# A change to a kernel

A Trainium2 kernel in raw Bass for eight cores. Each change is traced through the code before it is run; then its result is given, and at the end why.

## The inputs

From the reference program:

~~~python
kernel_name = 'mk_prb_d1_jaxref_1024_3d6b6d'
def setup_inputs(seed: int = 0):
    np.random.seed(seed)
    _w = jnp.asarray
    def _L0_attn_setup():
        import jax, jax.numpy as jnp
        import numpy as np
        D_K = 128
        key = jax.random.key(seed)
        ks = jax.random.split(key, 5)
        B, T, D = (4, 2048, 1024)
        scale = 0.02
        return {'x': jax.random.normal(ks[0], (B, T, D), dtype=jnp.float32), 'Wq': jax.random.normal(ks[1], (D, D_K), dtype=jnp.float32) * scale, 'Wk': jax.random.normal(ks[2], (D, D_K), dtype=jnp.float32) * scale, 'Wv': jax.random.normal(ks[3], (D, D_K), dtype=jnp.float32) * scale, 'Wo': jax.random.normal(ks[4], (D_K, D), dtype=jnp.float32) * scale}
    _L0_attn_in = _L0_attn_setup()
    def _L0_ffn_setup():
        import jax, jax.numpy as jnp
        import numpy as np
        B, S, D_MODEL, D_FF = (4, 2048, 1024, 4096)
        def _quantum_transform(hidden, theta, w_real, w_imag):
            imag = w_imag * jnp.sin(theta + hidden * 0.1)
            quantum_phase = jnp.cos(theta) * w_real + jnp.sin(theta) * w_imag
            return hidden + quantum_phase * imag * 0.1
        key = jax.random.key(seed)
        ks = jax.random.split(key, 8)
        return {'x': jax.random.normal(ks[0], (B, S, D_MODEL), dtype=jnp.float32), 'W1': jax.random.normal(ks[1], (D_MODEL, D_FF), dtype=jnp.float32) * (1.0 / np.sqrt(D_MODEL)), 'b1': jnp.zeros((D_FF,), dtype=jnp.float32), 'quantum_phases': jax.random.normal(ks[2], (D_FF,), dtype=jnp.float32) * (2.0 * np.pi), 'quantum_weights_real': jax.random.normal(ks[3], (D_FF,), dtype=jnp.float32) * 0.1, 'quantum_weights_imag': jax.random.normal(ks[4], (D_FF,), dtype=jnp.float32) * 0.1, 'W2': jax.random.normal(ks[5], (D_FF, D_MODEL), dtype=jnp.float32) * (1.0 / np.sqrt(D_FF)), 'b2': jnp.zeros((D_MODEL,), dtype=jnp.float32)}
    _L0_ffn_in = _L0_ffn_setup()
    _d = {
        "L0_attn_x": _L0_attn_in["x"],
        "L0_attn_Wq": _L0_attn_in["Wq"],
        "L0_attn_Wk": _L0_attn_in["Wk"],
        "L0_attn_Wv": _L0_attn_in["Wv"],
        "L0_attn_Wo": _L0_attn_in["Wo"],
        "L0_ffn_W1": _L0_ffn_in["W1"],
        "L0_ffn_b1": _L0_ffn_in["b1"],
        "L0_ffn_quantum_phases": _L0_ffn_in["quantum_phases"],
        "L0_ffn_quantum_weights_real": _L0_ffn_in["quantum_weights_real"],
        "L0_ffn_quantum_weights_imag": _L0_ffn_in["quantum_weights_imag"],
        "L0_ffn_W2": _L0_ffn_in["W2"],
        "L0_ffn_b2": _L0_ffn_in["b2"],
    }
    _x0 = _d["L0_attn_x"]
    _d["L0_attn_x"] = jax.random.normal(jax.random.fold_in(jax.random.key(seed), 1), (16, 2048, 1024), dtype=_x0.dtype)
    del _x0
    return _d
~~~

## The kernel

This version passes the check below.

~~~python
import math
import numpy as np
import ml_dtypes
from contextlib import ExitStack
import concourse.bass as bass
import concourse.mybir as mybir
from concourse.bass_utils import run_bass_kernel_spmd
F32 = mybir.dt.float32
BF16 = mybir.dt.bfloat16
AF = mybir.ActivationFunctionType
ALU = mybir.AluOpType
AX = mybir.AxisListType
NCORE = 8
T = 2048
D = 1024
DK = 128
DFF = 4096
NSEQ = 2
NTOK = NSEQ * T
NCD = D // 128
NCF = DFF // 128
GT = 256
NG = NTOK // GT
GPS = T // GT
QSCALE = float(DK) ** -0.5
LNEPS = 1e-5
LAG = 5
NRB = 12
XBAR = 3
XBAR_TILE = 5
WARM = 140
RELU_ACT = 16
HEAD = 2
NWIDE = 6
PIECES = (1,) * 20 + (2,) * 6
NPIECE = len(PIECES)
FIRST = [sum(PIECES[:p]) for p in range(NPIECE)]
PIECE_OF = [p for p in range(NPIECE) for _ in range(PIECES[p])]
MAGIC = 1.5 * 2.0 ** 23
PI_HI = 3.140625
PI_LO = math.pi - PI_HI
class Queue:
    def __init__(self, sem):
        self.sem = sem
        self.count = 0
        self.items = []
        self.passed = {}
    def after(self, *tokens):
        for tok in tokens:
            if tok is None:
                continue
            sem, value = tok
            if self.passed.get(sem.name, 0) >= value:
                continue
            self.passed[sem.name] = value
            self.items.append(lambda e, sem=sem, value=value: e.wait_ge(sem, value))
    def do(self, fn):
        self.items.append(fn)
    def mark(self, fn):
        self.count += 1
        self.items.append(lambda e: fn(e).then_inc(self.sem, 1))
        return (self.sem, self.count)
    def run(self, engine):
        for fn in self.items:
            fn(engine)
class Landing:
    def __init__(self, sem):
        self.sem = sem
        self.n = 0
    def start(self, queue, fn):
        self.n += 16
        queue.do(lambda e: fn(e).then_inc(self.sem, 16))
        return (self.sem, self.n)
def build_nc():
    nc = bass.Bass("TRN2", target_bir_lowering=False)
    def dram(name, shape, dt=F32, kind="ExternalInput"):
        return nc.dram_tensor(name, shape, dt, kind=kind).ap()
    x_in = dram("x", [NTOK, D])
    w1 = dram("w1", [D * DFF])
    w2 = dram("w2", [DFF * D])
    wqkv = dram("wqkv", [128, 3 * NCD * DK])
    wo = dram("wo", [DK, D])
    fpar = dram("fpar", [128, 4 * NCF + 8])
    b2rep = dram("b2rep", [128, D])
    maskd = dram("maskd", [128, 128], BF16)
    idn = dram("idn", [128, 128], BF16)
    out = dram("out", [NTOK, D], kind="ExternalOutput")
    with ExitStack() as ctx:
        def sbuf(name, shape, dt=F32):
            return ctx.enter_context(nc.sbuf_tensor(name, shape, dt))
        def psum(name, shape, dt=F32):
            return ctx.enter_context(nc.psum_tensor(name, shape, dt))
        def sem(name):
            return ctx.enter_context(nc.semaphore(name))
        W1_sb = sbuf("W1_sb", [128, NCD * DFF], BF16)
        W2_sb = sbuf("W2_sb", [128, NCF * D], BF16)
        Wqkv_sb = sbuf("Wqkv_sb", [128, 3 * NCD * DK], BF16)
        Wq_sb, Wk_sb, Wv_sb = (Wqkv_sb[:, i * NCD * DK:(i + 1) * NCD * DK]
                               for i in range(3))
        Wo_sb = sbuf("Wo_sb", [128, D], BF16)
        fp_sb = sbuf("fp_sb", [128, 4 * NCF + 8])
        fc_sb = fp_sb[:, 4 * NCF:4 * NCF + 8]
        Rp_sb = sbuf("Rp_sb", [128, NCF])
        ph_sb = sbuf("ph_sb", [128, NCF])
        idn_sb = sbuf("idn_sb", [128, 128], BF16)
        mask_sb = sbuf("mask_sb", [128, 128], BF16)
        X = [sbuf(f"X{i}", [128, D]) for i in range(5)]
        xn_tm = sbuf("xn_tm", [128, D], BF16)
        xn = [sbuf(f"xn{i}", [128, NCD * GT], BF16) for i in range(3)]
        Q_fm = sbuf("Q_fm", [128, GT], BF16)
        K_fm = sbuf("K_fm", [128, T], BF16)
        V_tm = sbuf("V_tm", [128, T], BF16)
        lg = sbuf("lg", [128, T])
        pr = sbuf("pr", [128, T], BF16)
        pT = sbuf("pT", [128, T], BF16)
        diag = sbuf("diag", [128, 128], BF16)
        o_fm = [sbuf(f"o_fm{i}", [128, GT], BF16) for i in range(2)]
        rb = [sbuf(f"rb{i}", [128, GT], BF16) for i in range(NRB)]
        ss = [sbuf(f"ss{i}", [128, GT], BF16) for i in range(2)]
        u2 = [sbuf(f"u2{i}", [128, GT]) for i in range(2)]
        bn = [sbuf(f"bn{i}", [128, 12]) for i in range(2)]
        mv = [sbuf(f"mv{i}", [128, 2]) for i in range(2)]
        rs = [sbuf(f"rs{i}", [128, 2]) for i in range(2)]
        mx = sbuf("mx", [128, 8])
        sm = [sbuf(f"sm{i}", [128, 2]) for i in range(2)]
        psO = [psum(f"psO{i}", [128, 512]) for i in range(4)]
        psW = [psum(f"psW{i}", [128, 512]) for i in range(2)]
        psA = [psum(f"psA{i}", [128, 512]) for i in range(2)]
        pe = Queue(sem("s_pe"))
        dve = Queue(sem("s_dve"))
        act = Queue(sem("s_act"))
        pool = Queue(sem("s_pool"))
        sp = Queue(sem("s_sp"))
        land = lambda name: Landing(sem(name))
        l_const = land("l_const")
        l_idn = land("l_idn")
        l_mask = land("l_mask")
        l_b2 = [land(f"l_b2_{i}") for i in range(5)]
        l_w1 = [land(f"l_w1_{i}") for i in range(NPIECE)]
        l_w2 = [land(f"l_w2_{i}") for i in range(NPIECE)]
        l_wqkv = land("l_wqkv")
        l_xt = land("l_xt")
        l_pt = land("l_pt")
        l_wo = land("l_wo")
        l_x = [land(f"l_x{i}") for i in range(5)]
        l_o = [[land(f"l_o{i}{h}") for h in range(2)] for i in range(5)]
        t_x = {}
        def load_x(tile, buf, *free):
            sp.after(*free)
            t_x[tile] = l_x[buf].start(sp, lambda e: e.dma_start(
                X[buf][:], x_in[tile * 128:(tile + 1) * 128, :]))
        t_const = l_const.start(sp, lambda e: e.dma_start(fp_sb[:], fpar))
        t_idn = l_idn.start(act, lambda e: e.dma_start(idn_sb[:], idn))
        for tile in range(4):
            load_x(tile, tile)
        t_mask = l_mask.start(sp, lambda e: e.dma_start(mask_sb[:], maskd))
        t_w1, t_w2 = {}, {}
        def load_w1(p):
            cols = NCD * PIECES[p] * 128
            src = w1[FIRST[p] * 128 * D:FIRST[p] * 128 * D + 128 * cols].rearrange(
                "(p c) -> p c", p=128)
            dst = W1_sb[:, FIRST[p] * D:FIRST[p] * D + cols]
            t_w1[p] = l_w1[p].start(pool, lambda e: e.dma_start(dst, src))
        def load_w2(p):
            cols = PIECES[p] * D
            src = w2[FIRST[p] * 128 * D:FIRST[p] * 128 * D + 128 * cols].rearrange(
                "(p c) -> p c", p=128)
            dst = W2_sb[:, FIRST[p] * D:FIRST[p] * D + cols]
            t_w2[p] = l_w2[p].start(pool, lambda e: e.dma_start(dst, src))
        def w1_block(c, k):
            p = PIECE_OF[c]
            at = FIRST[p] * D + (k * PIECES[p] + c - FIRST[p]) * 128
            return W1_sb[:, at:at + 128]
        t_ones = dve.mark(lambda e: e.memset(diag[:], 1.0))
        pe.after(t_ones)
        def idle_work(n):
            for _ in range(n):
                pe.do(lambda e: e.matmul(psO[3][:, 0:128], diag[:], diag[:], start=True,
                                         stop=True, skip_group_check=True))
        idle_work(WARM)
        b1c = fp_sb[:, 0:NCF]
        thc = fp_sb[:, NCF:2 * NCF]
        wrc = fp_sb[:, 2 * NCF:3 * NCF]
        wic = fp_sb[:, 3 * NCF:4 * NCF]
        tmp = [lg[:, i * NCF:(i + 1) * NCF] for i in range(6)]
        act.do(lambda e: e.preload_act_table_set("trig_and_small"))
        def angles():
            dve.after(t_const)
            k0 = dve.mark(lambda e: e.tensor_scalar(
                tmp[0], thc, 1.0 / math.pi, MAGIC, ALU.mult, ALU.add))
            dve.after(k0)
            k1 = dve.mark(lambda e: e.tensor_scalar(
                tmp[0], tmp[0], MAGIC, None, ALU.subtract))
            dve.after(k1)
            k2 = dve.mark(lambda e: e.scalar_tensor_tensor(
                tmp[1], tmp[0], -PI_HI, thc, ALU.mult, ALU.add))
            dve.after(k2)
            k3 = dve.mark(lambda e: e.scalar_tensor_tensor(
                tmp[1], tmp[0], -PI_LO, tmp[1], ALU.mult, ALU.add))
            act.after(k3)
            act.do(lambda e: e.activation(tmp[2], tmp[1], AF.Sin))
            t_sc = act.mark(lambda e: e.activation(
                tmp[3], tmp[1], AF.Sin, bias=fc_sb[:, 0:1]))
            return t_sc
        def phases(t_sc):
            dve.after(t_sc)
            k4 = dve.mark(lambda e: e.tensor_tensor(tmp[4], tmp[3], wrc, ALU.mult))
            k5 = dve.mark(lambda e: e.tensor_tensor(tmp[5], tmp[2], wic, ALU.mult))
            dve.after(k5)
            k6 = dve.mark(lambda e: e.tensor_tensor(tmp[4], tmp[4], tmp[5], ALU.add))
            dve.after(k6)
            t_rp = dve.mark(lambda e: e.scalar_tensor_tensor(
                Rp_sb[:], tmp[4], 0.1, wic, ALU.mult, ALU.mult))
            t_ph = dve.mark(lambda e: e.scalar_tensor_tensor(
                ph_sb[:], b1c, 0.1, tmp[1], ALU.mult, ALU.add))
            return t_rp, t_ph
        bank_no = [0]
        bank_free = [None, None]
        def take_bank():
            b = bank_no[0] % 2
            bank_no[0] += 1
            return b, bank_free[b]
        t_xn = {}
        xn_buf = [g % 3 for g in range(NG)]
        t_tm_free = {}
        f1_done = {}
        ln_ix = [0]
        def ln_stats(tile, buf):
            i = ln_ix[0] % 2
            ln_ix[0] += 1
            dve.after(t_x[tile])
            dve.do(lambda e: e.bn_stats(bn[i][:, 0:6], X[buf][:, 0:512]))
            t = dve.mark(lambda e: e.bn_stats(bn[i][:, 6:12], X[buf][:, 512:1024]))
            dve.after(t)
            t = dve.mark(lambda e: e.bn_aggr(mv[i][:], bn[i][:]))
            pool.after(t)
            t = pool.mark(lambda e: e.tensor_scalar(
                rs[i][:, 0:1], mv[i][:, 1:2], LNEPS, None, ALU.add))
            pool.after(t, t_const)
            t = pool.mark(lambda e: e.tensor_tensor(
                rs[i][:, 1:2], rs[i][:, 0:1], fc_sb[:, 1:2], ALU.pow))
            return i, t
        def ln_norm(buf, st, tm, tm_key):
            i, t = st
            dve.after(t, t_tm_free.get(tm_key))
            return dve.mark(lambda e: e.tensor_scalar(
                tm, X[buf][:], mv[i][:, 0:1], rs[i][:, 1:2],
                ALU.subtract, ALU.mult))
        def ln_transpose(tile, tm, tm_key, t_norm, copier):
            g, tt = divmod(tile, 2)
            b, free = take_bank()
            ps = psA[b][:].bitcast(BF16)
            pe.after(t_norm, t_idn, free)
            for k in range(NCD):
                fn = lambda e, k=k: e.transpose(
                    ps[:, k * 128:(k + 1) * 128], tm[:, k * 128:(k + 1) * 128],
                    idn_sb[:])
                if k < NCD - 1:
                    pe.do(fn)
            t = pe.mark(fn)
            t_tm_free[tm_key] = t
            copier.after(t, f1_done[g - 3] if g >= 3 else None)
            dst = xn[xn_buf[g]][:].rearrange("p (k n) -> p k n", k=NCD)[
                :, :, tt * 128:(tt + 1) * 128]
            src = ps.rearrange("p (k n) -> p k n", k=NCD)
            t_xn[g, tt] = bank_free[b] = copier.mark(
                (lambda e: e.copy(dst, src)) if copier is act else
                (lambda e: e.tensor_copy(dst, src)))
        def ln_move(tile, t_norm):
            g, tt = divmod(tile, 2)
            dst = xn[xn_buf[g]][:].rearrange("p (k n) -> p k n", k=NCD)[
                :, :, tt * 128:(tt + 1) * 128]
            sp.after(t_norm, f1_done[g - 3] if g >= 3 else None)
            t_xn[g, tt] = t_tm_free["tm"] = l_xt.start(
                sp, lambda e: e.dma_start_transpose(dst, xn_tm[:]))
        t_q, t_k, t_v = {}, {}, {}
        def qk(g):
            b, free = take_bank()
            xg = xn[xn_buf[g]]
            pe.after(t_xn[g, 0], t_xn[g, 1], t_wqkv, free)
            for col, w in ((0, Wq_sb), (GT, Wk_sb)):
                for k in range(NCD):
                    fn = lambda e, k=k, col=col, w=w: e.matmul(
                        psA[b][:, col:col + GT], w[:, k * DK:(k + 1) * DK],
                        xg[:, k * GT:(k + 1) * GT], start=(k == 0),
                        stop=(k == NCD - 1), skip_group_check=True)
                    if col == 0 or k < NCD - 1:
                        pe.do(fn)
            t = pe.mark(fn)
            pos = (g % GPS) * GT
            act.after(t)
            t_q[g] = act.mark(lambda e: e.activation(
                Q_fm[:], psA[b][:, 0:GT], AF.Copy, scale=QSCALE))
            t_k[g] = bank_free[b] = act.mark(lambda e: e.copy(
                K_fm[:, pos:pos + GT], psA[b][:, GT:2 * GT]))
        def vv(g):
            b, free = take_bank()
            xg = xn[xn_buf[g]]
            pe.after(t_wqkv, free)
            for tt in range(2):
                for k in range(NCD):
                    fn = lambda e, k=k, tt=tt: e.matmul(
                        psA[b][:, tt * 128:(tt + 1) * 128],
                        xg[:, k * GT + tt * 128:k * GT + (tt + 1) * 128],
                        Wv_sb[:, k * DK:(k + 1) * DK], start=(k == 0),
                        stop=(k == NCD - 1), skip_group_check=True)
                    if tt == 0 or k < NCD - 1:
                        pe.do(fn)
            t = pe.mark(fn)
            pos = (g % GPS) * GT
            act.after(t)
            t_v[g] = bank_free[b] = act.mark(lambda e: e.copy(
                V_tm[:, pos:pos + GT], psA[b][:, 0:GT]))
        state = {"exp": None, "pt": None, "pv": None}
        t_max, t_exp, t_diag, t_pt, t_o = {}, {}, {}, {}, {}
        wo_done = {}
        seg_w = lambda J, si: min((J % 16 + 1) * 128 - si * 512, 512)
        n_seg = lambda J: (J % 16) // 4 + 1
        def logits(J, si):
            g, half = divmod(J, 2)
            w = seg_w(J, si)
            last = si == n_seg(J) - 1
            b, free = take_bank()
            pe.after(t_q[g], t_k[g], free)
            t = pe.mark(lambda e: e.matmul(
                psA[b][:, 0:w], Q_fm[:, half * 128:(half + 1) * 128],
                K_fm[:, si * 512:si * 512 + w], start=True, stop=True,
                skip_group_check=True))
            dve.after(t, state["exp"])
            seen = w - 128 if last else w
            if seen:
                t = dve.mark(lambda e: e.tensor_scalar(
                    lg[:, si * 512:si * 512 + seen], psA[b][:, 0:seen], 1.0, None,
                    ALU.mult, ALU.max, accum_out=mx[:, si:si + 1]))
            if last:
                own = lg[:, si * 512 + seen:si * 512 + w]
                top = si + 1 if seen else si
                dve.after(t_mask)
                t = dve.mark(lambda e: e.tensor_tensor(
                    own, psA[b][:, seen:w], mask_sb[:], ALU.add))
                dve.after(t)
                t = dve.mark(lambda e: e.tensor_reduce(
                    mx[:, top:top + 1], own, AX.X, ALU.max))
                dve.after(t)
                t_max[J] = dve.mark(lambda e: e.tensor_reduce(
                    mx[:, 5:6], mx[:, 0:top + 1], AX.X, ALU.max, negate=True))
            bank_free[b] = t
        def expo(J):
            n = (J % 16 + 1) * 128
            act.do(lambda e: e.preload_act_table_set("exp_and_others"))
            act.after(t_max[J], state["pt"])
            state["exp"] = t_exp[J] = act.mark(lambda e: e.activation(
                pr[:, 0:n], lg[:, 0:n], AF.Exp, bias=mx[:, 5:6],
                accum_out=sm[J % 2][:, 0:1]))
            act.do(lambda e: e.preload_act_table_set("trig_and_small"))
            dve.after(t_exp[J])
            t = dve.mark(lambda e: e.reciprocal(sm[J % 2][:, 1:2], sm[J % 2][:, 0:1]))
            if J >= XBAR_TILE:
                dve.after(t)
                state["exp"] = t_diag[J] = dve.mark(lambda e: e.tensor_scalar(
                    pr[:, 0:n], pr[:, 0:n], sm[J % 2][:, 1:2], None, ALU.mult))
                return
            dve.after(t, state["pt"])
            t_diag[J] = dve.mark(lambda e: e.tensor_scalar(
                diag[:], idn_sb[:], sm[J % 2][:, 1:2], None, ALU.mult))
        def probs_move(J):
            n = (J % 16 + 1) * 128
            dst = pT[:, 0:n].rearrange("p (c q) -> p c q", q=128)
            sp.after(t_diag[J], state["pv"])
            state["pt"] = t_pt[J, n_seg(J) - 1] = l_pt.start(
                sp, lambda e: e.dma_start_transpose(dst, pr[:, 0:n]))
        def probs_t(J, si):
            w = seg_w(J, si)
            b, free = take_bank()
            pe.after(t_diag[J], free)
            for c in range(w // 128):
                fn = lambda e, c=c: e.matmul(
                    psA[b][:, c * 128:(c + 1) * 128],
                    pr[:, si * 512 + c * 128:si * 512 + (c + 1) * 128],
                    diag[:], start=True, stop=True, skip_group_check=True)
                if c < w // 128 - 1:
                    pe.do(fn)
            state["pt"] = t = pe.mark(fn)
            act.after(t)
            t_pt[J, si] = bank_free[b] = act.mark(lambda e: e.copy(
                pT[:, si * 512:si * 512 + w], psA[b][:, 0:w]))
        def weighted(J):
            g, half = divmod(J, 2)
            qi = J % 16
            b, free = take_bank()
            pe.after(t_pt[J, n_seg(J) - 1], t_v[g], free)
            for c in range(qi + 1):
                fn = lambda e, c=c: e.matmul(
                    psA[b][:, 0:128], V_tm[:, c * 128:(c + 1) * 128],
                    pT[:, c * 128:(c + 1) * 128], start=(c == 0),
                    stop=(c == qi), skip_group_check=True)
                if c < qi:
                    pe.do(fn)
            state["pv"] = t = pe.mark(fn)
            act.after(t, wo_done[g - 2] if g >= 2 else None)
            t_o[J] = bank_free[b] = act.mark(lambda e: e.copy(
                o_fm[g % 2][:, half * 128:(half + 1) * 128], psA[b][:, 0:128]))
        passes = [(g, a, b) for a, b in ((0, 6), (6, 12), (12, 18), (18, 25), (25, 32))
                  for g in range(2)]
        passes += [(g, 0, NCF) for g in range(2, NG)]
        units = [(0, c) for c in range(HEAD)]
        for c in range(NCF):
            units.append((1, c))
            if c + HEAD < NCF:
                units.append((0, c + HEAD))
        units += [(g, c) for g in range(2, NG) for c in range(NCF)]
        NU = len(units)
        unit_of = {units[u]: u for u in range(NU)}
        turns = [(unit_of[g, c], c == a, c == b - 1, b == NCF)
                 for g, a, b in passes for c in range(a, b)]
        wide = psW + psO
        wide_ss = [ss[0][:], ss[1][:]] + [
            lg[:, 1536 + 128 * i:1664 + 128 * i].bitcast(BF16) for i in range(NWIDE - 2)]
        rb_free = [(i, None) for i in range(NRB)]
        rb_of, rb_ix = {}, {}
        t_sin, t_stt, t_relu = {}, {}, {}
        bank_out = [None] * 4
        res = {}
        t_res = {}
        def f1(u):
            g, c = units[u]
            xg = xn[xn_buf[g]]
            bank = wide[u] if u < NWIDE else psW[u % 2]
            sines = wide_ss[u] if u < NWIDE else ss[u % 2][:]
            old = u - NWIDE if u < NWIDE + 2 else u - 2
            pe.after(t_w1[PIECE_OF[c]], t_xn[g, 0], t_xn[g, 1], t_stt.get(old))
            for k in range(NCD):
                fn = lambda e, k=k: e.matmul(
                    bank[:, 0:GT], w1_block(c, k), xg[:, k * GT:(k + 1) * GT],
                    start=(k == 0), stop=(k == NCD - 1), skip_group_check=True)
                if k < NCD - 1:
                    pe.do(fn)
            t = pe.mark(fn)
            f1_done[g] = t
            act.after(t, t_ph, t_stt.get(old))
            t_sin[u] = act.mark(lambda e: e.activation(
                sines, bank[:, 0:GT], AF.Sin, scale=0.1, bias=ph_sb[:, c:c + 1]))
            if u >= 1:
                relu(u - 1)
            dve.after(t_sin[u], t_rp, t_relu[u - 2] if 2 <= u < RELU_ACT + 2 else None)
            t_stt[u] = dve.mark(lambda e: e.scalar_tensor_tensor(
                u2[u % 2][:], sines, Rp_sb[:, c:c + 1],
                bank[:, 0:GT], ALU.mult, ALU.add))
        def on_act(u):
            return 4 <= u < RELU_ACT and u % 2 == 0
        def relu(u):
            c = units[u][1]
            i, free = rb_free.pop(0)
            rb_of[u] = rb[i]
            if on_act(u):
                act.after(t_stt[u], free)
                t_relu[u] = act.mark(lambda e: e.activation(
                    rb_of[u][:], u2[u % 2][:], AF.Relu, bias=b1c[:, c:c + 1]))
            else:
                dve.after(t_stt[u], free)
                t_relu[u] = dve.mark(lambda e: e.tensor_scalar(
                    rb_of[u][:], u2[u % 2][:], b1c[:, c:c + 1], 0.0,
                    ALU.add, ALU.max))
            rb_ix[u] = i
        def evict(g, i, done, final):
            tt, h = divmod(i, 2)
            xt = X[res[g][tt]]
            dve.after(done, t_res[g][tt] if final else None)
            partial[g, i] = bank_out[i] = dve.mark(lambda e: e.tensor_tensor(
                xt[:, h * 512:(h + 1) * 512], psO[i][:],
                xt[:, h * 512:(h + 1) * 512], ALU.add))
            return bank_out[i]
        def store(g, i, t):
            tt, h = divmod(i, 2)
            buf = res[g][tt]
            tile = 2 * g + tt
            sp.after(t)
            return l_o[buf][h].start(sp, lambda e: e.dma_start(
                out[tile * 128:(tile + 1) * 128, h * 512:(h + 1) * 512],
                X[buf][:, h * 512:(h + 1) * 512]))
        x_free = []
        partial = {}
        def wo_share(g):
            pe.after(t_wo, t_o[2 * g], t_o[2 * g + 1])
            for i in range(4):
                tt, h = divmod(i, 2)
                fn = lambda e, i=i, tt=tt, h=h: e.matmul(
                    psO[i][:], o_fm[g % 2][:, tt * 128:(tt + 1) * 128],
                    Wo_sb[:, h * 512:(h + 1) * 512], start=False,
                    stop=False, skip_group_check=True)
                if i < 3:
                    pe.do(fn)
            wo_done[g] = pe.mark(fn)
        def f2(ns):
            us = [turns[n][0] for n in ns]
            g = units[us[0]][0]
            first, last, final = turns[ns[0]][1], turns[ns[-1]][2], turns[ns[-1]][3]
            for u in us:
                pe.after(t_relu[u], t_w2[PIECE_OF[units[u][1]]])
            for i in range(4):
                tt, h = divmod(i, 2)
                if first:
                    pe.after(bank_out[i] if ns[0] else t_stt.get(2 + i))
                for u in us:
                    c = units[u][1]
                    fn = lambda e, i=i, tt=tt, h=h, u=u, c=c: e.matmul(
                        psO[i][:], rb_of[u][:, tt * 128:(tt + 1) * 128],
                        W2_sb[:, c * D + h * 512:c * D + (h + 1) * 512],
                        start=first and u == us[0], stop=last and u == us[-1],
                        skip_group_check=True)
                    if u == us[-1] and (last or i == 3):
                        done = pe.mark(fn)
                    else:
                        pe.do(fn)
                if last:
                    t = evict(g, i, done, final)
                    if final:
                        t = store(g, i, t)
                        if h == 1:
                            buf = res[g][tt]
                            x_free.append((buf, (
                                (l_o[buf][0].sem, l_o[buf][0].n), t)))
            for u in us:
                rb_free.append((rb_ix[u], done))
            for fn in after_turn.pop(ns[-1], []):
                fn()
        plan = {}
        after_turn = {}
        def at(slot, fn):
            plan.setdefault(slot, []).append(fn)
        ln_state = {}
        def take_x(tile):
            buf, free = x_free.pop(0)
            load_x(tile, buf, *free)
            return buf
        def plan_ln(g):
            base = 32 * (g - 2)
            a, b = 2 * g, 2 * g + 1
            def load(tile):
                ln_state[tile] = 4 if tile == 4 else take_x(tile)
            def stats(tile):
                ln_state[tile] = (ln_state[tile], ln_stats(tile, ln_state[tile]))
            def norm(tile):
                buf, st = ln_state[tile]
                t = ln_norm(buf, st, xn_tm[:], "tm")
                ln_state[tile] = t
                x_free.append((buf, (t,)))
            def trans(tile):
                if tile >= 2 * XBAR:
                    ln_move(tile, ln_state[tile])
                else:
                    ln_transpose(tile, xn_tm[:], "tm", ln_state[tile], dve)
            if a == 4:
                ln_state[a] = 4
            else:
                at(base + 6, lambda: load(a))
            sa, na, lb, ta, sb, nb, tb = {
                2: (21, 22, 23, 25, 30, 31, 33), 3: (12, 13, 15, 30, 20, 33, 34),
            }.get(g, (10, 15, 15, 18, 22, 26, 27))
            at(base + sa, lambda: stats(a))
            at(base + na, lambda: norm(a))
            at(base + lb, lambda: load(b))
            at(base + ta, lambda: trans(a))
            at(base + sb, lambda: stats(b))
            at(base + nb, lambda: norm(b))
            at(base + tb, lambda: trans(b))
        def usual_lag(slot):
            return 9 if slot < 62 else LAG
        lag = {}
        def plan_tile(J, l0, e0, t0, p0):
            for si in range(n_seg(J)):
                at(l0 + si, lambda si=si: logits(J, si))
                if J < XBAR_TILE:
                    at(t0 + 2 * (si // 2), lambda si=si: probs_t(J, si))
            at(e0, lambda: expo(J))
            if J >= XBAR_TILE:
                at(e0 + 1, lambda: probs_move(J))
            at(p0, lambda: weighted(J))
            for slot, less in ((2, 2), (3, 2), (4, 1), (5, 1)):
                lag[e0 + slot] = usual_lag(e0 + slot) - less
        def plan_att(g):
            base = 32 * (g - 1)
            a, b = 2 * g, 2 * g + 1
            q0 = base + (7 if g == 3 else 3)
            at(q0, lambda: qk(g))
            at(q0 + 1, lambda: vv(g))
            for si in range(n_seg(a)):
                at(q0 + 2 + si, lambda si=si: logits(a, si))
                at(base + (16, 18, 20, 21)[si], lambda si=si: logits(b, si))
            at(base + 10, lambda: expo(a))
            at(base + 22, lambda: expo(b))
            at(base + 11, lambda: probs_move(a))
            at(base + 26, lambda: weighted(a))
            at(base + 28, lambda: probs_move(b))
            at(base + 33, lambda: weighted(b))
            few = 2 if a % 16 >= 4 else 3
            for s, e, left in ((12, 14, few), (14, 17, 3), (17, 19, 4),
                               (24, 26, few), (26, 29, 3), (29, 33, 4)):
                for slot in range(base + s, base + e):
                    lag[slot] = left
        def plan_res(g):
            base = 32 * g
            def load(tt):
                res.setdefault(g, []).append(take_x(2 * g + tt))
            for tt in range(2):
                at(base + 16 + 2 * tt, lambda tt=tt: load(tt))
                at(base + 19 + 2 * tt, lambda tt=tt: add_b2(g, tt, t_x[2 * g + tt]))
            at(base + 14, lambda: wo_share(g))
        def add_b2(g, tt, *ready):
            buf = res[g][tt]
            pool.after(*ready)
            t = l_b2[buf].start(pool, lambda e: e.dma_start(
                X[buf][:], b2rep, accum_op=ALU.add))
            t_res.setdefault(g, []).append(t)
        tms = [(xn_tm[:], "tm"), (pr[:, 0:D], "p0"), (pr[:, D:2 * D], "p1"),
               (lg[:, 1024:1536].bitcast(BF16), "lg")]
        sts, norms = {}, {}
        def norm(tile):
            norms[tile] = ln_norm(tile, sts[tile], *tms[tile])
        def stats(tile):
            sts[tile] = ln_stats(tile, tile)
        t_sc = angles()
        pool.after(t_sc)
        for p in range(4):
            load_w1(p)
        stats(0)
        load_w1(4)
        t_rp, t_ph = phases(t_sc)
        stats(1)
        load_w1(5)
        load_w1(6)
        norm(0)
        norm(1)
        ln_transpose(0, *tms[0], norms[0], act)
        idle_work(8)
        ln_transpose(1, *tms[1], norms[1], act)
        idle_work(10)
        stats(2)
        stats(3)
        norm(2)
        norm(3)
        def load_all(*pieces):
            for which, p in pieces:
                (load_w1 if which == 1 else load_w2)(p)
        load_all((2, 0), (2, 1), (2, 2), (2, 3), (2, 4), (2, 5), (1, 7), (1, 8), (1, 9),
                 (1, 10))
        t_wqkv = l_wqkv.start(pool, lambda e: e.dma_start(Wqkv_sb[:], wqkv))
        load_all((1, 11), (2, 6), (2, 7), (1, 12), (2, 8), (2, 9), (2, 10), (2, 11),
                 (1, 13), (1, 14))
        t_wo = l_wo.start(pool, lambda e: e.dma_start(Wo_sb[:], wo))
        load_all((1, 15), (1, 16), (1, 17), (2, 12), (2, 13), (1, 18), (2, 14), (2, 15),
                 (2, 16), (2, 17), (1, 19), (1, 20), (1, 21), (2, 18), (2, 19), (1, 22),
                 (2, 20), (2, 21), (2, 22), (1, 23), (1, 24), (1, 25), (2, 23), (2, 24),
                 (2, 25))
        at(0, lambda: idle_work(8))
        for tile in (2, 3):
            at(1, lambda tile=tile: ln_transpose(tile, *tms[tile], norms[tile], act))
            at(1, lambda: idle_work(16))
        at(16, lambda: load_x(4, 4, t_stt[14]))
        def first_attention():
            state["exp"] = t_rp
            dve.after(t_tm_free["lg"], t_ph)
            state["pt"] = t_tm_free["p1"]
            act.after(t_tm_free["p0"])
        res[0], res[1] = [0, 1], [2, 3]
        turn_of = {p: sum(b - a for _, a, b in passes[:p]) for p in range(11)}
        for g, p in ((0, 6), (1, 7)):
            after_turn[turn_of[p] + 2] = [lambda g=g: wo_share(g)]
            after_turn[turn_of[p + 1] - 1] = [lambda g=g: [
                add_b2(g, tt, partial[g, 2 * tt], partial[g, 2 * tt + 1])
                for tt in range(2)]]
        for g, slot in ((0, 20), (1, 28), (2, 37)):
            at(slot, lambda g=g: qk(g))
            at(slot + 1, lambda g=g: vv(g))
        at(22, first_attention)
        plan_tile(0, 22, 23, 27, 29)
        plan_tile(1, 24, 27, 31, 32)
        plan_tile(2, 33, 34, 38, 39)
        plan_tile(3, 35, 38, 42, 43)
        plan_tile(4, 40, 43, 47, 50)
        plan_tile(5, 48, 54, 58, 62)
        for slot in range(64):
            lag.setdefault(slot, usual_lag(slot))
        for g in range(2, NG):
            plan_ln(g)
        for g in range(2, NG):
            if g >= 3:
                plan_att(g)
            plan_res(g)
        pass_end = [n for n in range(NU) if turns[n][2]]
        end_of = [min(e for e in pass_end if e >= n) for n in range(NU)]
        nxt = 0
        for slot in range(NU + 4):
            if slot < NU:
                f1(slot)
            elif slot == NU:
                relu(NU - 1)
            for fn in plan.pop(slot, []):
                fn()
            while nxt < NU and slot - nxt >= lag.get(slot, LAG):
                end = end_of[nxt]
                ns = [nxt] if nxt < end - 2 else list(range(nxt, end + 1))
                if len(ns) > 1 and slot < end + min(3, lag.get(slot, LAG)):
                    break
                assert all(turns[n][0] < slot for n in ns)
                f2(ns)
                nxt = ns[-1] + 1
        assert nxt == NU and not plan and not after_turn
        for buf in range(5):
            for h in range(2):
                if l_o[buf][h].n:
                    sp.after((l_o[buf][h].sem, l_o[buf][h].n))
        with nc.Block() as block:
            @block.sync
            def _(e):
                sp.run(e)
            @block.gpsimd
            def _(e):
                pool.run(e)
            @block.vector
            def _(e):
                dve.run(e)
            @block.scalar
            def _(e):
                act.run(e)
            @block.tensor
            def _(e):
                pe.run(e)
    return nc
def kernel(L0_attn_x, L0_attn_Wq, L0_attn_Wk, L0_attn_Wv, L0_attn_Wo,
           L0_ffn_W1, L0_ffn_b1, L0_ffn_quantum_phases,
           L0_ffn_quantum_weights_real, L0_ffn_quantum_weights_imag,
           L0_ffn_W2, L0_ffn_b2):
    f32 = lambda a: np.ascontiguousarray(np.asarray(a, dtype=np.float32))
    x = f32(L0_attn_x)
    wq, wk, wv, wo = f32(L0_attn_Wq), f32(L0_attn_Wk), f32(L0_attn_Wv), f32(L0_attn_Wo)
    w1, w2 = f32(L0_ffn_W1), f32(L0_ffn_W2)
    b2 = f32(L0_ffn_b2)
    def by_piece(w, axes):
        return np.concatenate([np.ascontiguousarray(
            w(slice(128 * FIRST[p], 128 * (FIRST[p] + PIECES[p]))).transpose(axes)
        ).reshape(-1) for p in range(NPIECE)])
    w1r = by_piece(lambda f: w1[:, f].reshape(NCD, 128, -1), (1, 0, 2))
    w2r = by_piece(lambda f: w2[f].reshape(-1, 128, D), (1, 0, 2))
    rows = lambda w: w.reshape(NCD, 128, DK).transpose(1, 0, 2).reshape(128, NCD * DK)
    wqkv = np.ascontiguousarray(np.concatenate([rows(wq), rows(wk), rows(wv)], axis=1))
    per_feat = lambda a: f32(a).reshape(NCF, 128).T
    fpar = np.ascontiguousarray(np.concatenate(
        [per_feat(L0_ffn_b1), per_feat(L0_ffn_quantum_phases),
         per_feat(L0_ffn_quantum_weights_real),
         per_feat(L0_ffn_quantum_weights_imag)], axis=1))
    b2rep = np.ascontiguousarray(np.broadcast_to(b2.reshape(1, D), (128, D)))
    maskd = np.where(np.triu(np.ones((128, 128), dtype=bool), k=1),
                     np.float32(-1e9), np.float32(0.0)).astype(ml_dtypes.bfloat16)
    idn = np.eye(128, dtype=ml_dtypes.bfloat16)
    fcst = np.zeros((128, 8), dtype=np.float32)
    fcst[:, 0] = math.pi / 2
    fcst[:, 1] = -0.5
    fpar = np.ascontiguousarray(np.concatenate([fpar, fcst], axis=1))
    nc = build_nc()
    in_maps = []
    for i in range(NCORE):
        xc = np.ascontiguousarray(x[NSEQ * i:NSEQ * (i + 1)].reshape(NTOK, D))
        in_maps.append({
            "x": xc, "w1": w1r, "w2": w2r, "wqkv": wqkv, "wo": wo,
            "fpar": fpar, "b2rep": b2rep, "maskd": maskd, "idn": idn,
        })
    res = run_bass_kernel_spmd(nc, in_maps, core_ids=list(range(NCORE)))
    outs = [r["out"].reshape(NSEQ, T, D) for r in res.results]
    return np.ascontiguousarray(np.concatenate(outs, axis=0))
~~~

## The check

Each version is built for the chip and then run in the instruction-level simulator with its race detector on. The run must end, and the outputs must be finite and agree with the reference within bounds. A version can fail by a data race, a semaphore race, a deadlock, NaN or inf, wrong values, a read of memory that it has not written, or a refusal by the build. The simulator fills memory that was never written with NaN and refuses most reads of bytes that still belong to an earlier tile. The race detector takes semaphore waits and drains, with what follows from them, as order. Queue order serves between TensorE's matmuls and transposes, except in the row-tile case below; on another engine it does not order a compute instruction's write after an earlier compute instruction's read, whatever the distance. It also counts as data races, when nothing orders them, two engines on one PSUM bank and 32-partition quadrant, reads included; two matmuls from different row tiles of one tiling mode into one bank and quadrant; and two Pool instructions in which different Q7 cores both read or both write the same 16 partitions, the cores being counted from each operand's start partition. A wait on an engine's compute instruction covers its earlier compute instructions. Most reads of SBUF or PSUM bytes last written under another tensor's name are refused, padding included.

## Change 1, to the kernel above

~~~diff
--- before.py
+++ after.py
@@ -26,10 +26,10 @@
 LNEPS = 1e-5
 LAG = 5
 NRB = 12
-XBAR = 3
+XBAR = 4
 XBAR_TILE = 5
 WARM = 140
-RELU_ACT = 16
+RELU_ACT = 64
 HEAD = 2
 NWIDE = 6
 PIECES = (1,) * 20 + (2,) * 6
@@ -233,8 +233,8 @@
             t = dve.mark(lambda e: e.bn_stats(bn[i][:, 6:12], X[buf][:, 512:1024]))
             dve.after(t)
             t = dve.mark(lambda e: e.bn_aggr(mv[i][:], bn[i][:]))
-            pool.after(t)
-            t = pool.mark(lambda e: e.tensor_scalar(
+            dve.after(t)
+            t = dve.mark(lambda e: e.tensor_scalar(
                 rs[i][:, 0:1], mv[i][:, 1:2], LNEPS, None, ALU.add))
             pool.after(t, t_const)
             t = pool.mark(lambda e: e.tensor_tensor(
@@ -246,7 +246,7 @@
             return dve.mark(lambda e: e.tensor_scalar(
                 tm, X[buf][:], mv[i][:, 0:1], rs[i][:, 1:2],
                 ALU.subtract, ALU.mult))
-        def ln_transpose(tile, tm, tm_key, t_norm, copier):
+        def ln_transpose(tile, tm, tm_key, t_norm, *copiers):
             g, tt = divmod(tile, 2)
             b, free = take_bank()
             ps = psA[b][:].bitcast(BF16)
@@ -259,25 +259,31 @@
                     pe.do(fn)
             t = pe.mark(fn)
             t_tm_free[tm_key] = t
-            copier.after(t, f1_done[g - 3] if g >= 3 else None)
             dst = xn[xn_buf[g]][:].rearrange("p (k n) -> p k n", k=NCD)[
                 :, :, tt * 128:(tt + 1) * 128]
             src = ps.rearrange("p (k n) -> p k n", k=NCD)
-            t_xn[g, tt] = bank_free[b] = copier.mark(
-                (lambda e: e.copy(dst, src)) if copier is act else
-                (lambda e: e.tensor_copy(dst, src)))
+            share = NCD // len(copiers)
+            t_xn[g, tt] = []
+            for q, copier in enumerate(copiers):
+                copier.after(t, f1_done[g - 3] if g >= 3 else None)
+                to, of = (a[:, q * share:(q + 1) * share] for a in (dst, src))
+                t_xn[g, tt].append(copier.mark(
+                    (lambda e, to=to, of=of: e.copy(to, of)) if copier is act else
+                    (lambda e, to=to, of=of: e.tensor_copy(to, of))))
+            bank_free[b] = t_xn[g, tt][-1]
         def ln_move(tile, t_norm):
             g, tt = divmod(tile, 2)
             dst = xn[xn_buf[g]][:].rearrange("p (k n) -> p k n", k=NCD)[
                 :, :, tt * 128:(tt + 1) * 128]
             sp.after(t_norm, f1_done[g - 3] if g >= 3 else None)
-            t_xn[g, tt] = t_tm_free["tm"] = l_xt.start(
+            t_tm_free["tm"] = l_xt.start(
                 sp, lambda e: e.dma_start_transpose(dst, xn_tm[:]))
+            t_xn[g, tt] = [t_tm_free["tm"]]
         t_q, t_k, t_v = {}, {}, {}
         def qk(g):
             b, free = take_bank()
             xg = xn[xn_buf[g]]
-            pe.after(t_xn[g, 0], t_xn[g, 1], t_wqkv, free)
+            pe.after(*t_xn[g, 0], *t_xn[g, 1], t_wqkv, free)
             for col, w in ((0, Wq_sb), (GT, Wk_sb)):
                 for k in range(NCD):
                     fn = lambda e, k=k, col=col, w=w: e.matmul(
@@ -400,7 +406,7 @@
             act.after(t, wo_done[g - 2] if g >= 2 else None)
             t_o[J] = bank_free[b] = act.mark(lambda e: e.copy(
                 o_fm[g % 2][:, half * 128:(half + 1) * 128], psA[b][:, 0:128]))
-        passes = [(g, a, b) for a, b in ((0, 6), (6, 12), (12, 18), (18, 25), (25, 32))
+        passes = [(g, a, b) for a, b in ((0, 6), (6, 14), (14, 23), (23, 32))
                   for g in range(2)]
         passes += [(g, 0, NCF) for g in range(2, NG)]
         units = [(0, c) for c in range(HEAD)]
@@ -416,7 +422,9 @@
         wide = psW + psO
         wide_ss = [ss[0][:], ss[1][:]] + [
             lg[:, 1536 + 128 * i:1664 + 128 * i].bitcast(BF16) for i in range(NWIDE - 2)]
-        rb_free = [(i, None) for i in range(NRB)]
+        rb_all = [r[:] for r in rb] + [pT[:, T // 2 + i * GT:T // 2 + (i + 1) * GT]
+                                       for i in range(4)]
+        rb_free = [(i, None) for i in range(len(rb_all))]
         rb_of, rb_ix = {}, {}
         t_sin, t_stt, t_relu = {}, {}, {}
         bank_out = [None] * 4
@@ -428,7 +436,7 @@
             bank = wide[u] if u < NWIDE else psW[u % 2]
             sines = wide_ss[u] if u < NWIDE else ss[u % 2][:]
             old = u - NWIDE if u < NWIDE + 2 else u - 2
-            pe.after(t_w1[PIECE_OF[c]], t_xn[g, 0], t_xn[g, 1], t_stt.get(old))
+            pe.after(t_w1[PIECE_OF[c]], *t_xn[g, 0], *t_xn[g, 1], t_stt.get(old))
             for k in range(NCD):
                 fn = lambda e, k=k: e.matmul(
                     bank[:, 0:GT], w1_block(c, k), xg[:, k * GT:(k + 1) * GT],
@@ -450,16 +458,18 @@
             return 4 <= u < RELU_ACT and u % 2 == 0
         def relu(u):
             c = units[u][1]
+            if u >= 64:
+                rb_free[:] = [f for f in rb_free if f[0] < NRB]
             i, free = rb_free.pop(0)
-            rb_of[u] = rb[i]
+            rb_of[u] = rb_all[i]
             if on_act(u):
                 act.after(t_stt[u], free)
                 t_relu[u] = act.mark(lambda e: e.activation(
-                    rb_of[u][:], u2[u % 2][:], AF.Relu, bias=b1c[:, c:c + 1]))
+                    rb_of[u], u2[u % 2][:], AF.Relu, bias=b1c[:, c:c + 1]))
             else:
                 dve.after(t_stt[u], free)
                 t_relu[u] = dve.mark(lambda e: e.tensor_scalar(
-                    rb_of[u][:], u2[u % 2][:], b1c[:, c:c + 1], 0.0,
+                    rb_of[u], u2[u % 2][:], b1c[:, c:c + 1], 0.0,
                     ALU.add, ALU.max))
             rb_ix[u] = i
         def evict(g, i, done, final):
@@ -555,7 +565,7 @@
             else:
                 at(base + 6, lambda: load(a))
             sa, na, lb, ta, sb, nb, tb = {
-                2: (21, 22, 23, 25, 30, 31, 33), 3: (12, 13, 15, 30, 20, 33, 34),
+                2: (21, 22, 23, 25, 30, 31, 33), 3: (12, 13, 15, 30, 20, 31, 33),
             }.get(g, (10, 15, 15, 18, 22, 26, 27))
             at(base + sa, lambda: stats(a))
             at(base + na, lambda: norm(a))
@@ -565,7 +575,7 @@
             at(base + nb, lambda: norm(b))
             at(base + tb, lambda: trans(b))
         def usual_lag(slot):
-            return 9 if slot < 62 else LAG
+            return 11 if slot < 62 else LAG
         lag = {}
         def plan_tile(J, l0, e0, t0, p0):
             for si in range(n_seg(J)):
@@ -581,11 +591,10 @@
         def plan_att(g):
             base = 32 * (g - 1)
             a, b = 2 * g, 2 * g + 1
-            q0 = base + (7 if g == 3 else 3)
-            at(q0, lambda: qk(g))
-            at(q0 + 1, lambda: vv(g))
+            at(base + 3, lambda: qk(g))
+            at(base + 4, lambda: vv(g))
             for si in range(n_seg(a)):
-                at(q0 + 2 + si, lambda si=si: logits(a, si))
+                at(base + 5 + si, lambda si=si: logits(a, si))
                 at(base + (16, 18, 20, 21)[si], lambda si=si: logits(b, si))
             at(base + 10, lambda: expo(a))
             at(base + 22, lambda: expo(b))
@@ -623,9 +632,9 @@
         pool.after(t_sc)
         for p in range(4):
             load_w1(p)
+        t_rp, t_ph = phases(t_sc)
         stats(0)
         load_w1(4)
-        t_rp, t_ph = phases(t_sc)
         stats(1)
         load_w1(5)
         load_w1(6)
@@ -633,7 +642,7 @@
         norm(1)
         ln_transpose(0, *tms[0], norms[0], act)
         idle_work(8)
-        ln_transpose(1, *tms[1], norms[1], act)
+        ln_transpose(1, *tms[1], norms[1], act, dve)
         idle_work(10)
         stats(2)
         stats(3)
@@ -642,20 +651,20 @@
         def load_all(*pieces):
             for which, p in pieces:
                 (load_w1 if which == 1 else load_w2)(p)
-        load_all((2, 0), (2, 1), (2, 2), (2, 3), (2, 4), (2, 5), (1, 7), (1, 8), (1, 9),
+        load_all((2, 0), (2, 1), (1, 7), (2, 2), (2, 3), (2, 4), (2, 5), (1, 8), (1, 9),
                  (1, 10))
         t_wqkv = l_wqkv.start(pool, lambda e: e.dma_start(Wqkv_sb[:], wqkv))
-        load_all((1, 11), (2, 6), (2, 7), (1, 12), (2, 8), (2, 9), (2, 10), (2, 11),
-                 (1, 13), (1, 14))
+        load_all((1, 11), (1, 12), (2, 6), (2, 7), (1, 13), (2, 8), (2, 9), (1, 14))
         t_wo = l_wo.start(pool, lambda e: e.dma_start(Wo_sb[:], wo))
-        load_all((1, 15), (1, 16), (1, 17), (2, 12), (2, 13), (1, 18), (2, 14), (2, 15),
-                 (2, 16), (2, 17), (1, 19), (1, 20), (1, 21), (2, 18), (2, 19), (1, 22),
-                 (2, 20), (2, 21), (2, 22), (1, 23), (1, 24), (1, 25), (2, 23), (2, 24),
-                 (2, 25))
+        load_all((2, 10), (2, 11), (2, 12), (2, 13), (1, 15), (1, 16), (1, 17), (1, 18),
+                 (1, 19), (1, 20), (2, 14), (2, 15), (2, 16), (2, 17), (1, 21), (2, 18),
+                 (2, 19), (2, 20), (2, 21), (1, 22), (1, 23), (1, 24), (2, 22), (1, 25),
+                 (2, 23), (2, 24), (2, 25))
         at(0, lambda: idle_work(8))
-        for tile in (2, 3):
-            at(1, lambda tile=tile: ln_transpose(tile, *tms[tile], norms[tile], act))
-            at(1, lambda: idle_work(16))
+        at(1, lambda: ln_transpose(2, *tms[2], norms[2], act))
+        at(1, lambda: idle_work(16))
+        at(1, lambda: ln_transpose(3, *tms[3], norms[3], act, dve))
+        at(1, lambda: idle_work(10))
         at(16, lambda: load_x(4, 4, t_stt[14]))
         def first_attention():
             state["exp"] = t_rp
@@ -663,8 +672,8 @@
             state["pt"] = t_tm_free["p1"]
             act.after(t_tm_free["p0"])
         res[0], res[1] = [0, 1], [2, 3]
-        turn_of = {p: sum(b - a for _, a, b in passes[:p]) for p in range(11)}
-        for g, p in ((0, 6), (1, 7)):
+        turn_of = {p: sum(b - a for _, a, b in passes[:p]) for p in range(9)}
+        for g, p in ((0, 4), (1, 5)):
             after_turn[turn_of[p] + 2] = [lambda g=g: wo_share(g)]
             after_turn[turn_of[p + 1] - 1] = [lambda g=g: [
                 add_b2(g, tt, partial[g, 2 * tt], partial[g, 2 * tt + 1])
@@ -684,7 +693,7 @@
         for g in range(2, NG):
             plan_ln(g)
         for g in range(2, NG):
-            if g >= 3:
+            if g >= XBAR - 1:
                 plan_att(g)
             plan_res(g)
         pass_end = [n for n in range(NU) if turns[n][2]]
~~~

### Trace

1. Hunks in order.
- `XBAR` 3→4: tiles 6 and 7 now go through `ln_transpose` with copier `dve`. `RELU_ACT` 16→64: even units 4..62 run relu on ScalarE.
- `ln_stats`: the `+LNEPS` write of `rs[i][:, 0:1]` moves from Pool to VectorE (`s_dve`).
- `ln_transpose` takes `*copiers` and splits the evacuation of `psA[b]` into `share` blocks. `t_xn` becomes a list, and `bank_free[b]` is the last copier's token.
- `ln_move` wraps its token in a list; `qk`, `f1`: unpack the list.
- `passes`: four ranges instead of five.
- `rb_all`: four extra relu buffers in `pT[:, 1024:2048]`, filtered out in `relu` from u = 64.
- `plan_ln` g = 3: `nb`, `tb` 33, 34 → 31, 33. `usual_lag` 9→11. `plan_att`: `qk` at base+3 for every g.
- Prologue: `phases` before `stats(0)`; tiles 1 and 3 use `act, dve`; weight loads reordered.
- `turn_of` range 9, p = 4, 5; `g >= XBAR - 1`.

2. `ln_stats`. VectorE runs `bn_aggr`, then `dve.after(t)`, then the add into `rs[i][:, 0:1]`, so the same-engine read of `mv[i]` waits. Pool's pow waits with `pool.after(t, t_const)`. Can the VectorE write for tile n+2 overtake Pool's read of the same `rs[i][:, 0:1]` for tile n? `stats(2)` reuses i = 0. It is queued after `norm(0)`, whose `dve.after(t, ...)` names the Pool pow token of tile 0. That wait precedes the new write on the VectorE queue, which closes it.

3. `ln_transpose(0, *tms[0], norms[0], act)`. `take_bank` gives b = 0, `share` = 8, and there is one copier. `t_xn[0, 0]` = [act token] and `bank_free[0]` is that token. One engine reads `psA[0]`.

4. `ln_transpose(1, *tms[1], norms[1], act, dve)`. `take_bank` gives b = 1 with `free` None. `psA[1]` is `[128, 512]` fp32, 2048 bytes per partition, which is one bank. `ps` is its BF16 view of 1024 columns, and the eight transposes fill k = 0..7, 256 bytes each. `share` = 8 // 2 = 4.
- q = 0: `act.after(t, None)`, then `e.copy` reads `src[:, 0:4]`, bytes 0..1023 on partitions 0..127.
- q = 1: `dve.after(t, None)`, then `e.tensor_copy` reads `src[:, 4:8]`, bytes 1024..2047 on partitions 0..127.
The destinations are disjoint k blocks of `xn[0]`, both legal SBUF writes.

5. Does anything order the two reads? Both wait on the same token `t`, the last transpose on `s_pe`.
- VectorE side: before this copy the queue holds `angles`, `phases`, `stats(0)`, `stats(1)`, `norm(0)`, `norm(1)`. Its only wait on `s_act` is `dve.after(t_sc)`, value 1. ScalarE's marks are `t_sc` = 1, the tile-0 copy = 2 and the tile-1 copy = 3. Value 3 is not awaited on this queue before the copy.
- Through TensorE: the transposes of tile 1 wait on `t_norm`, `t_idn` and `free` = None. Nothing later on `s_act` can lie behind them.
- ScalarE side: its waits before the copy are `k3` on `s_dve` and two `s_pe` tokens. The PE token carries `norms[1]`, a VectorE mark earlier than VectorE's copy.
Neither copy is ordered after the other.

6. Is that a conflict, given both are reads of disjoint columns? The check counts "two engines on one PSUM bank and 32-partition quadrant, reads included" as a data race. The Trainium skill, PSUM — Partial Sum Buffer, states that ScalarE and VectorE reads on one bank and quadrant collide on the chip even at disjoint columns, and that PSUM is to be guarded by bank and quadrant, not by address. Both copies span all four quadrants of the bank of `psA[1]`. This is a race on every schedule, in the prologue before slot 0.

7. Slot 1. Tile 2 takes b = 0 and waits on the act token of tile 0. Tile 3 takes b = 1 with `free` = `t_xn[0, 1][-1]`, the VectorE token only. Do its transposes overwrite bytes 0..1023 while ScalarE still reads them? `f1(0)` at slot 0 queued `pe.after(..., *t_xn[0, 1], ...)`, which names both tokens and sits earlier on the TensorE queue, so that gap is shut. Tile 3's two copies then repeat step 5: same token `t`, same bank, no wait between them. VectorE's latest `s_act` wait is `t_sin[0]`, earlier than ScalarE's tile-3 copy. That is a second instance.

8. A correction to the slot order in step 7: the loop calls `f1(slot)` before `plan.pop(slot)`. `units[1]` with `HEAD` = 2 is (0, 1), so `f1(1)` needs only `t_xn[0, *]`. VectorE's latest `s_act` wait before the tile-3 copy is therefore `t_sin[1]`, still earlier than ScalarE's copy. `units[2]` = (1, 0) finds `t_xn[1, 0]` and `t_xn[1, 1]` set at slot 2.

9. `RELU_ACT` = 64. ScalarE's relu reads `u2[u % 2]`. The next write, `t_stt[u + 2]`, waits on `t_relu[u - 2] if 2 <= u < RELU_ACT + 2`, which scales with the constant and covers u up to 65.

10. Passes and build. Pass lengths are 6, 6, 8, 8, 9, 9, 9, 9, so `turn_of` = 0, 6, 12, 20, 28, 37, 46, 55, 64. `wo_share(0)` follows turn 30 and `wo_share(1)` turn 39; `add_b2` follows turns 36 and 45. With lag 11, turn 30 issues no earlier than slot 39, after `weighted(1)` at slot 32. Turn 39 issues at about slot 50, after `weighted(3)` at 43. The assertion `turns[n][0] < slot`: turn 19 is (0, 13), unit 24, and the group 17..19 goes at about slot 28. Turn 36 is (0, 22), unit 42; the group 34..36 needs slot − 34 ≥ lag, and with `lag[42]` = 10 and `lag[43]` = 10 the earliest is slot 43 or later, above 42. The load lists still name w1 pieces 0..25 and w2 pieces 0..25 once each.

11. `rb_all` extras in `pT[:, 1024:2048]`. `probs_t` for J ≤ 4 writes at most columns 0..639, and `probs_move` first passes column 1024 at J = 8 (n = 1152), near slot 107. The last `f2` reading an extra buffer concerns a unit below 64 and precedes `weighted(7)` on TensorE, whose token `state["pv"]` gates that move.

12. g = 3. `trans(7)` is at slot 32 + 33 = 65 and `qk(3)` at 64 + 3 = 67, so `t_xn[3, 1]` exists. The copier waits on `f1_done[0]` before overwriting `xn[0]`. `norm(7)` at slot 63 waits on `t_tm_free["tm"]` from `trans(6)` at slot 62. `XBAR - 1` = 3 keeps the gate of `plan_att` at g >= 3 as before.

13. Weighing. No build refusal turned up in steps 8, 10 and 12. The first fault met should be the unordered ScalarE and VectorE reads of `psA[1]` for tile 1 in the prologue, certain on every schedule, with tile 3 at slot 1 behind it. The expected outcome is a data race reported as a PSUM bank conflict.

Verdict before the run: it fails with a data race (chance of passing: 4 in 100).

### Result

The version failed with a data race.

~~~text
PsumBankConflict: PSUM bank conflict (core 0): DVE READ(psA1) and the earlier Activation READ(psA1) both use PSUM bank 7, partitions 0-31, and nothing orders them: the earlier instruction is Activation instruction #5 and engine DVE is only synchronized with Activation instructions through #3.
Prior Instruction I-3709 : ACT TensorCopy out=[dt.bfloat16@xn0_set+128:[[2048, 128], [256, 4], [1, 128]]] in=[dt.bfloat16@psA1_set:[[1024, 128], [1, 512]]]  update:S[s_act]++1
Current Instruction I-650 : DVE TensorCopy out=[dt.bfloat16@xn0_set+1152:[[2048, 128], [256, 4], [1, 128]]] in=[dt.bfloat16@psA1_set+512:[[1024, 128], [1, 512]]]  update:S[s_dve]++1
~~~

## Trying a fix

Step 5 found this: DVE's READ(psA1) of tile 1 is synchronized with Activation only through #3, the earlier Activation READ(psA1) is #5, and both use bank 7. The repair must order each later copier behind the preceding one, in the shared helper, which also mends tile 3.

~~~diff
--- before.py
+++ after.py
@@ -266,5 +266,5 @@
             t_xn[g, tt] = []
             for q, copier in enumerate(copiers):
-                copier.after(t, f1_done[g - 3] if g >= 3 else None)
+                copier.after(t, f1_done[g - 3] if g >= 3 else None, *t_xn[g, tt])
                 to, of = (a[:, q * share:(q + 1) * share] for a in (dst, src))
                 t_xn[g, tt].append(copier.mark(
~~~

For q = 1 the list holds ScalarE's token, so VectorE's read starts after ScalarE's has finished, for tiles 1 and 3; the token in bank_free then covers both. With one copier the list is empty. No cycle arises: ScalarE's copy needs only the transposes, which need earlier VectorE marks. No buffer or count changes. The remaining risk is another race hidden behind the first, in the relu buffers or the new passes; steps 9 to 12 found none. Chance of passing: 88 in 100.

The patched version passed the check.

The pass confirms that no race, deadlock or wrong value remains in the simulator; the patched version was not run on a chip. The patch cures the fault and gives up the overlap of ScalarE's and VectorE's halves. The forecast's "ScalarE's copy needs only the transposes" leaves out queue order: for tile 3 the sines of `f1(0)` and `f1(1)` also stand ahead in its queue, and they too need only earlier work. Its "must" is too strong: giving the whole evacuation to one engine would also remove the conflict.

## Why change 1 failed

The rule is the check's own and agrees with the Trainium skill, PSUM — Partial Sum Buffer: two engines may not use one bank and quadrant at once, even as readers of disjoint columns. By that page a chip is harmed too when the copies overlap: a collision error, status 1004, and mostly wrong data read. One token released both copies, and nothing kept them apart. Before the change a single `copier` read the whole bank.

The trace in hindsight. Steps 4 to 6 decided it, with the right pair and cause.

Step 10 miscounts. Unit (0, c) is 2c − 1 for c ≥ 2, so "(0, 13), unit 24" is unit 25 and "(0, 22), unit 42" is unit 43. The group 17..19 issues at slot 26, where the lag is 9, not "about slot 28", so the assertion holds by one slot. The group 34..36 issues at slot 45.

Step 7's "`t_sin[0]`" is `t_sin[1]`, as step 8 corrected.

The second instance, tile 3, was not reported by the failing run; the patched version orders it through the same line of `ln_transpose`. It keeps the changes of steps 2 and 9 to 12, which settles them for the check only.

To carry over. When a PSUM evacuation is split between ScalarE and VectorE, check whether the two parts share a bank and quadrant; if they do, disjoint columns do not help, and something must order the two copies, such as a wait of one on the other's token.
